# A change to a kernel

A Trainium2 kernel in raw Bass. Each change is traced through the code before it is run; then its result is given, and at the end why.

## The inputs

The reference program's inputs, by name, type and shape:

~~~text
x: float32 [50000, 128]
src: int32 [50000]
dst: int32 [50000]
edge_attr_70: float32 [50000, 70]
edge_weight: float32 [50000]
L0_gnn_W_self0: float32 [128, 128]
L0_gnn_W_neigh0: float32 [128, 128]
L0_gnn_b0: float32 [128]
L0_gnn_W_self1: float32 [128, 128]
L0_gnn_W_neigh1: float32 [128, 128]
L0_gnn_b1: float32 [128]
L1_gnn_Wf: float32 [449, 128]
L1_gnn_bf: float32 [128]
L1_gnn_Wq: float32 [128, 128]
L1_gnn_Wk: float32 [128, 128]
L1_gnn_Wa: float32 [128, 1]
L1_gnn_Wu: float32 [128, 128]
L1_gnn_bu: float32 [128]
L2_gnn_W: float32 [128, 128]
L2_gnn_b: float32 [128]
L2_gnn_bn_gamma: float32 [128]
L2_gnn_bn_beta: float32 [128]
L2_gnn_ln_gamma: float32 [128]
L2_gnn_ln_beta: float32 [128]
L3_gnn_W: float32 [3, 128, 128]
L3_gnn_b: float32 [3, 128]
~~~

## The kernel

This version passes the check below. Parts that the changes do not touch are left out, as marked.

~~~python
from contextlib import ExitStack
import concourse.bass as bass
from concourse import mybir
F32 = mybir.dt.float32
BF16 = mybir.dt.bfloat16
F16 = mybir.dt.float16
I32 = mybir.dt.int32
ALU = mybir.AluOpType
ACT = mybir.ActivationFunctionType
AX = mybir.AxisListType
P = 128
N_REAL = 50000
D = 128
TILES = 392
NP = TILES * P
STEPS = 2 * TILES
GT = 4
GROUPS = TILES // GT
RING = 7
SPARE = 16
HALF = 4
REGION = 8
SPT = 16
SLOTS = RING * GT
LANDING = 2
EA = 70
EF = 65
ZW = 130
# ... lines 29 to 34 left out
    def __init__(self, handle, base=WARM):
        self.sem, self.base = handle, base
    def at(self, n):
        return n + self.base
    def advance(self, n):
        self.base += n
class Chain:
    def __init__(self, signal, eng, rounds=0, per_round=0):
        self.counter, self.eng, self.start, self.n = signal, eng, rounds * per_round, 0
    def mark(self, ins):
        ins.then_inc(self.counter.sem, 1)
        self.n += 1
        return self.counter.at(self.start + self.n)
    def wait(self, value=None):
        self.eng.wait_ge(self.counter.sem, self.counter.at(self.start + self.n) if value is None else value)
# ... lines 50 to 59 left out
        self.step_done = sig("step_done")
# ... lines 61 to 66 left out
        self.out_ready = sig("out_ready")
# ... lines 68 to 71 left out
        self.part_ready = sig("part_ready")
# ... lines 73 to 86 left out
        self.second_add = sig("second_add")
class Program:
    pass
def rows(ap, first, tiles):
    return ap[bass.ds(first * P, tiles * P), :].rearrange("(t p) d -> p t d", p=P)
def setup(k, ctx):
    nc = k.nc
    def sb(name, shape, dt=F32):
        return ctx.enter_context(nc.sbuf_tensor(name, shape, dt))
    def sig(name, base=WARM):
        return Signal(ctx.enter_context(nc.semaphore(name)), base)
    def dram(name, shape, dt=F32):
        return nc.dram_tensor(name, shape, dt, kind="Internal").ap()
    k.ps = ctx.enter_context(nc.psum_tensor("ps", [P, 8, 512], F32))
    k.ident = sb("ident", [P, P])
# ... lines 102 to 115 left out
    k.weight = sb("weight_dst", [P, STEPS + SPT])
    k.idx = {o: sb("idx_" + o, [P, TILES + SLOTS], I32) for o in ("dst", "src")}
    k.edge_src = sb("edge_src", [P, TILES + SLOTS], I32)
    k.edge_dst = sb("edge_dst", [P, TILES + SLOTS], I32)
    k.ctl_slot = {o: sb("ctl_slot_" + o, [1, STEPS], I32) for o in ("dst", "src")}
# ... lines 121 to 134 stand in the diff
    k.z = dram("z", [NP, ZW])
    k.res = [dram(f"residual{n}", [NP, D]) for n in range(2)]
    k.elu_out = dram("elu_out", [NP, D])
    k.rec = {"dst": dram("rec_dst", [NP, 4]), "src": dram("rec_src", [NP, 2])}
    k.last_step_dram = dram("last_step", [2, 512])
    k.sp_dma = [sig(f"sp_dma{n}", 0) for n in range(RING)]
    k.pool_dma = [sig(f"pool_dma{n}", 0) for n in range(RING)]
    k.pool_pair = [sig(f"pool_pair{n}", 0) for n in range(2)]
    k.sp_second = [sig(f"sp_second{n}", 0) for n in range(RING)]
    k.sp_store = [sig(f"sp_store{n}", 0) for n in range(SPT // HALF)]
    k.act_store = [sig(f"act_store{n}", 0) for n in range(SPT // HALF)]
    k.dve_chain = sig("dve_chain")
    k.pool_pass, k.dve_pass, k.sp_pass = (ctx.enter_context(nc.semaphore(n)) for n in
# ... lines 148 to 152 left out
def constants_and_loads(k, ins):
    nc, s = k.nc, k.s
    wf = ins["L1_gnn_Wf"]
    loads = [(k.w["self0"][:, :], ins["L0_gnn_W_self0"]), (k.w["neigh0"][:, :], ins["L0_gnn_W_neigh0"]),
# ... lines 157 to 169 left out
    for name, b in biases.items():
        to = k.b_row[name] if name in k.b_row else k.b[name][:, 0, :]
        loads.append((to[:, :], b.partition_broadcast(P)))
    sp_loads = loads[len(k.act_store):]
    first = k.sp_store + k.sp_dma + k.sp_second
# ... lines 175 to 177 left out
    with ExitStack() as ctx:
        lane_i = ctx.enter_context(nc.sbuf_tensor("lane_i", [P, P], I32))
        diff_i = ctx.enter_context(nc.sbuf_tensor("diff_i", [P, P], I32))
        made = ctx.enter_context(nc.semaphore("consts_made"))
        block = ctx.enter_context(nc.Block())
        @block.sync
        def _(sp):
            for signal, (to, of) in zip(sp_signals, sp_loads):
                sp.dma_start(to, of).then_inc(signal.sem, 16)
            for signal in first:
                sp.wait_ge(signal.sem, signal.base)
        @block.scalar
        def _(act):
            for signal, (to, of) in zip(k.act_store, loads):
                act.dma_start(to, of).then_inc(signal.sem, 16)
            for signal in k.act_store:
                act.wait_ge(signal.sem, signal.base)
        @block.gpsimd
        def _(pool):
            pool.iota(lane_i[:, :], pattern=[[1, P]], base=0, channel_multiplier=0).then_inc(made, 1)
            pool.iota(diff_i[:, :], pattern=[[1, P]], base=0, channel_multiplier=-1).then_inc(made, 1)
# ... lines 199 to 226 left out
def order_edges(k, ins, starts):
    nc, s = k.nc, k.s
    keys = ("src", "dst")
    with ExitStack() as ctx:
        def sb(name, shape, dt=F32):
            return ctx.enter_context(nc.sbuf_tensor(name, shape, dt))
        def sem(name):
            return ctx.enter_context(nc.semaphore(name))
# ... lines 235 to 248 left out
        before = sb("before", [P, P], BF16)
# ... lines 250 to 262 left out
        deg_ps = [k.ps[:, 2, 0:TILES], k.ps[:, 3, 0:TILES]]
# ... lines 264 to 321 left out
        with nc.Block() as block:
            @block.vector
            def _(dve):
# ... lines 325 to 333 left out
                def group(g, half, first):
                    c = Chain(k.dve_chain, dve, g, per)
                    for q in range(GT):
# ... lines 337 to 340 left out
                        for n, o in enumerate(keys):
                            dve.wait_ge(ranks_ready.sem, ranks_ready.at(t * 2 + n + 1))
                            dve.tensor_tensor_reduce(
                                products[:, n, q, :], onehot[:, q, n, :], count_ps[o][:, 0:TILES], 1.0, 0.0,
                                ALU.mult, ALU.add, pos[:, half, n, q:q + 1]).then_inc(ranked.sem, 1)
# ... lines 346 to 370 left out
                for half in range(2):
                    group(half, half, half == 0)
                with dve.Fori(1, GROUPS // 2) as it:
                    for half in range(2):
                        group(it * 2 + half, half, False)
                dve.wait_ge(counted.sem, counted.at(TILES))
                c = Chain(k.dve_chain, dve, GROUPS, per)
# ... lines 378 to 386 stand in the diff
                k.dve_end = k.dve_chain.at(GROUPS * per + c.n)
                k.dve_total = GROUPS * per + c.n
            @block.scalar
            def _(act):
                with act.Fori(0, TILES // DEPTH) as it:
                    for b in range(DEPTH):
                        t = it * DEPTH + b
                        act.wait_ge(lane_ready.sem, lane_ready.at(t + 1))
                        for part in range(3):
                            act.activation(lane_hot[:, b, 1 + part, :], lane_hot[:, b, 0, :], ACT.Copy,
                                           scale=ew_part[part][:, bass.ds(t, 1)]).then_inc(weighted_ready.sem, 1)
# ... lines 398 to 404 stand in the diff
                    for part in range(4):
                        if part == 0:
                            pe.wait_ge(lane_ready.sem, lane_ready.at(t + 1))
                        else:
                            pe.wait_ge(weighted_ready.sem, weighted_ready.at(t * 3 + part))
                        mm = pe.matmul(deg_ps[min(part, 1)], lane_hot[:, b, part, :], onehot[:, b, 1, :],
                                       start=first and part < 2, stop=True, skip_group_check=True)
                    mm.then_inc(counted.sem, 1)
                def tile(t, b, first):
                    for n, o in enumerate(keys):
                        if not (first and b == 0):
# ... lines 416 to 419 left out
                        pe.matmul(count_ps[o][:, 0:TILES], before[:, :], onehot[:, b, n, :], start=False,
                                  stop=True, skip_group_check=True).then_inc(ranks_ready.sem, 1)
# ... lines 422 to 430 left out
            def _(pool):
                with pool.Fori(0, GROUPS // 2) as it:
                    for half in range(2):
                        g = it * 2 + half
                        pool.wait_ge(k.dve_chain.sem, k.dve_chain.at(g * 6 + 6))
# ... lines 436 to 452 left out
def tile_starts(k, keys, tile_i, bins, count_ps, starts):
    nc, s = k.nc, k.s
    LOW = 16
# ... lines 456 to 459 left out
    with ExitStack() as ctx:
        def sb(name, shape, dt=F32):
            return ctx.enter_context(nc.sbuf_tensor(name, shape, dt))
# ... lines 463 to 465 left out
        first_i, first = sb("first_i", [P, LOW], I32), sb("first_f", [P, LOW])
        counts = sb("counts", [P, 2, LOW])
        bins_f = sb("bins_f", [P, TILES + 1])
        after = sb("after", [P, 4, TILES + 1])
        ones = sb("ones_starts", [P, P])
        counted, tiles_made, starts_done = (ctx.enter_context(nc.semaphore(n)) for n in (
            "highs_lows_counted", "tiles_made", "starts_done"))
        with nc.Block() as block:
            @block.gpsimd
            def _(pool):
                pool.iota(first_i[:, :], pattern=[[1, LOW]], base=0, channel_multiplier=LOW).then_inc(tiles_made, 1)
            @block.vector
            def _(dve):
# ... lines 479 to 491 left out
                def hots(part, first):
                    for n in range(2):
                        if not first:
                            dve.wait_ge(s.step_done.sem, s.step_done.at(part * 2 + n - 1))
# ... lines 496 to 504 left out
                for n in range(2):
                    dve.wait_ge(s.step_done.sem, s.step_done.at(2 * PARTS - 1 + n))
# ... lines 507 to 511 left out
                for n in range(2):
                    for l in range(LOW):
                        if n * LOW + l >= 4:
                            dve.wait_ge(s.mm_done.sem, s.mm_done.at(n * LOW + l - 3))
                        dve.tensor_scalar(after[:, l % 4, :], bins_f[:, :], first[:, l:l + 1],
                                          counts[:, n, l:l + 1], ALU.is_gt, ALU.mult
                                          ).then_inc(s.part_ready.sem, 1)
# ... lines 519 to 523 left out
            def _(pe):
                def count(part, first):
                    for n in range(2):
                        pe.wait_ge(s.onehot_ready.sem, s.onehot_ready.at(part * 2 + n + 1))
# ... lines 528 to 532 left out
                        mm.then_inc(s.step_done.sem, 1)
# ... lines 534 to 536 left out
                for n, o in enumerate(keys):
                    for l in range(LOW):
                        pe.wait_ge(s.part_ready.sem, s.part_ready.at(n * LOW + l + 1))
                        pe.matmul(count_ps[o], ones[:, :], after[:, l % 4, :], start=(l == 0), stop=True,
                                  skip_group_check=True).then_inc(s.mm_done.sem, 1)
# ... lines 542 to 545 left out
def plan_steps(k, number, o, starts):
    nc, s = k.nc, k.s
    with ExitStack() as ctx:
        def sb(name, shape, dt=F32):
            return ctx.enter_context(nc.sbuf_tensor(f"{name}_{o}", shape, dt))
        def sem(name):
            return ctx.enter_context(nc.semaphore(f"{name}_{o}"))
        width = 4 if o == "dst" else 2
        half = STEPS // 2
        recs = sb("sorted", [P, TILES, width])
        k_i, k_f = sb("k_i", [P, STEPS], I32), sb("k_f", [P, STEPS])
# ... lines 557 to 560 left out
        index_i, index = sb("index_i", [P, 4], I32), sb("index", [P, 4])
# ... lines 562 to 566 left out
        ones = sb("ones_f", [P, P])
        ik = sb("ik", [P, STEPS])
        jk = sb("jk", [P, STEPS])
        jk128 = sb("jk128", [P, STEPS])
        row = sb("row", [1, 6, STEPS])
# ... lines 572 to 578 stand in the diff
        cols = k.rel[o]
        values = [recs[:, :, 0]] + ([recs[:, :, 2]] if o == "dst" else [])
        with nc.Block() as block:
            @block.sync
            def _(sp):
# ... lines 584 to 593 left out
            def _(pool):
                pool.iota(k_i[:, :], pattern=[[1, STEPS]], base=0, channel_multiplier=0).then_inc(iotas, 1)
                pool.iota(thr_i[:, :], pattern=[[P * P, 4]], base=P - 1, channel_multiplier=P).then_inc(iotas, 1)
                pool.iota(index_i[:, :], pattern=[[P, 4]], base=0, channel_multiplier=1).then_inc(iotas, 1)
# ... lines 598 to 600 left out
            def _(dve):
# ... lines 602 to 633 left out
                for v in range(len(values)):
                    for n, (_, size) in enumerate(CHUNKS):
                        to = (node_t, w_t)[v]
# ... lines 637 to 664 left out
                c.mark(dve.scalar_tensor_tensor(row_i[:, 2, :], row_i[:, 2, :], -float(SLOTS), row_i[:, 0, :],
                                                ALU.mult, ALU.add))
                c.wait()
                row_width = D if o == "dst" else ZW
                dve.tensor_scalar(k.ctl_slot[o][:, :], row_i[:, 2, :], float(row_width), None, ALU.mult)
                c.mark(dve.tensor_tensor(row[:, 4, :], row[:, 3, :], row[:, 0, :], ALU.mult))
                c.mark(dve.tensor_scalar(row_i[:, 1, :], row_i[:, 0, :], 2, None, ALU.arith_shift_right))
                c.wait()
                c.mark(dve.tensor_tensor(row[:, 5, :], row[:, 4, :], row[:, 2, :], ALU.add))
                dve.tensor_scalar(k.ctl_ready[o][:, :], row_i[:, 1, REGION - 1::REGION], 1.0 + LANDING, None,
                                  ALU.add)
                c.wait()
                for parity in range(2):
# ... lines 678 to 715 stand in the diff
                dve.tensor_scalar(k.ctl_free[o][:, lag:], ls_row[:, GT - 1:(GROUPS - lag) * GT:GT], 1.0, None,
                                  ALU.add)
                dve.wait_ge(loaded, 16)
                dve.tensor_copy(k.idx[o][:, 0:TILES], recs[:, :, 1])
                k.dve_chain.advance(c.n)
            @block.tensor
            def _(pe):
                pe.wait_ge(loaded, 16)
                for v, value in enumerate(values):
                    for n, (first, size) in enumerate(CHUNKS):
                        mm = pe.transpose(k.ps[0:size, v, n * P:(n + 1) * P], value[:, first:first + size],
# ... lines 727 to 739 left out
def level(k, pool, signals):
    top = max(signal.base for signal in signals)
    for signal in signals:
        if signal.base < top:
            pool.sem_inc(signal.sem, top - signal.base)
            signal.base = top
    return top
def sum_over_nodes(k, o, table, width, out, weighted=False):
# ... lines 748 to 750 left out
    turns = STEPS // SPT
    counted = (s.onehot_ready, s.step_done, s.acc_done)
    top = max(signal.base for signal in counted)
    with ExitStack() as ctx:
        def sb(name, shape, dt=F32):
            return ctx.enter_context(nc.sbuf_tensor(k.name(name), shape, dt))
        ring = sb("ring", [P, SLOTS * width])
        acc = sb("acc", [P, SPT, width])
        hot = sb("hot", [P, 2 * HALF, P])
# ... lines 760 to 764 left out
        def _(pool):
# ... lines 766 to 773 left out
            with pool.Fori(0, GROUPS // RING // 2) as pair:
                for b in range(2):
                    it = pair * 2 + b
                    for r in range(RING):
# ... lines 778 to 785 left out
                        pool.wait_ge(s.step_done.sem, s.step_done.at(free))
# ... lines 787 to 795 left out
        def _(dve):
            def onehot(step):
                q = step % SPT
                scale = (weight[:, q:q + 1], ALU.mult) if weighted else (None, ALU.bypass)
# ... lines 800 to 805 left out
            with dve.Fori(0, turns) as it:
# ... lines 807 to 810 left out
                for half in range(SPT // HALF):
                    region = {1: 2, 3: 3}.get(half)
# ... lines 813 to 826 left out
        def _(pe):
            with pe.Fori(0, turns * 2) as m:
                now = pe.snap(m * REGION + top)
                need = pe.value_load(k.ctl_ready[o][0:1, bass.ds(m, 1)], min_val=1, max_val=GROUPS + LANDING)
                places = nc.values_load_multi_w_load_instructions(
                    k.ctl_slot[o][0:1, bass.ds(m * REGION, REGION)], engines=[pe.engine], min_val=0,
                    max_val=(SLOTS - 1) * width, skip_runtime_bounds_check_because="worked out by plan_steps")[1]
# ... lines 834 to 841 left out
        def _(sp):
            with sp.Fori(0, turns) as it:
# ... lines 844 to 846 left out
                for region in range(2):
                    rows_to = nc.values_load_multi_w_load_instructions(
                        k.ctl_out[o][0:1, 0, bass.ds((it * 2 + region) * HALF, HALF)], engines=[sp.engine],
                        min_val=0, max_val=NP + SPARE * P - P, skip_runtime_bounds_check_because="worked out by plan_steps")[1]
# ... lines 851 to 862 left out
        def _(act):
# ... lines 864 to 871 left out
            with act.Fori(0, turns) as it:
# ... lines 873 to 875 left out
                for region in range(2):
                    rows_to = nc.values_load_multi_w_load_instructions(
                        k.ctl_out[o][0:1, 1, bass.ds((it * 2 + region) * HALF, HALF)], engines=[act.engine],
                        min_val=0, max_val=NP + SPARE * P - P, skip_runtime_bounds_check_because="worked out by plan_steps")[1]
# ... lines 880 to 894 left out
            for half in range(SPT // HALF):
                act.wait_ge(k.act_store[half].sem, k.act_store[half].at(turns * (HALF // 2 * 16)))
        for r in range(RING):
            k.pool_dma[r].advance(GT * 16 * (GROUPS // RING))
        for half in range(SPT // HALF):
# ... lines 900 to 909 left out
def fold_layers(k):
    nc = k.nc
    with ExitStack() as ctx:
        def sb(name, shape):
            return ctx.enter_context(nc.sbuf_tensor(name, shape, F32))
        turned = sb("turned", [P, 4, P])
        two = sb("w_two", [P, P])
        turns_done, turns_copied, two_done, two_copied, rows_done, rows_copied = (
            ctx.enter_context(nc.semaphore(n)) for n in
# ... lines 919 to 942 left out
                dve.tensor_copy(k.b_row["g0"][:, :], k.ps[:, 3, 0:P])
                dve.tensor_copy(k.b_row["g1"][:, :], k.ps[:, 4, 0:P]).then_inc(rows_copied, 1)
def graph_pass(k, table, out, out_scale, row=None, tiles=None):
    nc, s = k.nc, k.s
    o = "dst"
# ... lines 948 to 969 stand in the diff
                pool.tensor_copy(staged[:, b, :], k.idx[o][:, bass.ds(turn * SLOTS, SLOTS)]
                                 ).then_inc(s.idx_staged.sem, 1)
            def announce(rounds, r):
                pool.wait_ge(k.pool_dma[r].sem, k.pool_dma[r].at(rounds * (GT * 16)))
                pool.sem_inc(s.tiles_ready.sem, 1)
            stage(0, 0)
            with pool.Fori(0, GROUPS // RING // 2) as pair:
                for b in range(2):
                    it = pair * 2 + b
                    for r in range(RING):
# ... lines 980 to 987 left out
                        pool.wait_ge(s.step_done.sem, s.step_done.at(free))
                        pool.sem_inc(k.pool_pass, 1)
                        for q in range(r * GT, (r + 1) * GT):
                            pool.indirect_dma_start(
                                ring[:, q * D:(q + 1) * D], None, table,
                                bass.IndirectOffsetOnAxis(ap=staged[:, b, q:q + 1], axis=0)
                            ).then_inc(k.pool_dma[r].sem, 16)
            for r in range(RING - LANDING, RING):
# ... lines 996 to 1010 stand in the diff
                        dve.wait_ge(s.step_done.sem, now + (region * REGION + (half + 1) * HALF - HOTS))
                        q = region * REGION + half * HALF
# ... lines 1013 to 1025 stand in the diff
                for region in range(2):
                    places = nc.values_load_multi_w_load_instructions(
# ... lines 1028 to 1090 stand in the diff
                for n in range(UNROLL):
                    load(lap, n + LEAD)
                    store(lap, n)
            for n in range(UNROLL):
                if n + LEAD < UNROLL:
                    load(laps - 1, n + LEAD)
                store(laps - 1, n)
            for r in range(RING):
                sp.wait_ge(k.sp_second[r].sem, k.sp_second[r].at(16 * (GROUPS // RING)))
        for r in range(RING):
            k.pool_dma[r].advance(GT * 16 * (GROUPS // RING))
            k.sp_dma[r].advance(16 * loads * (GROUPS // RING))
            k.sp_second[r].advance(16 * (GROUPS // RING))
        s.idx_staged.advance(GROUPS // RING + 1)
        s.tiles_ready.advance(GROUPS + LANDING)
        s.onehot_ready.advance(STEPS // HALF)
# ... lines 1107 to 1112 stand in the diff
    @property
    def b(self):
        return self.r % 2
    @property
    def done(self):
# ... lines 1118 to 1127 left out
    def landed(self, dmas):
        return self.loop.rounds(self.loop.k.sp_dma[self.r].base, dmas, (self.n - self.r) // RING + 1)
# ... lines 1130 to 1135 left out
class Round:
    def __init__(self, k, eng, it):
        self.k, self.eng, self.it, self.known = k, eng, it, {}
# ... lines 1139 to 1144 left out
    def count(self, n):
        first = self.value("first", lambda: self.it * RING + self.k.top)
# ... lines 1147 to 1149 left out
def by_groups(k, eng, *parts):
    def turn(loop, r, ends):
        for lag, part in parts:
            n = r - lag
            if not ends or 0 <= loop.it * RING + n < GROUPS:
                part(Turn(loop, loop.it * RING + n, n % RING, loop.it + n // RING, n))
    first = Round(k, eng, 0)
# ... lines 1157 to 1162 left out
    end = Round(k, eng, GROUPS // RING)
    for r in range(max(lag for lag, _ in parts)):
        turn(end, r, True)
def node_pass(k, loads, stores, engines, tallies, used_up=()):
# ... lines 1167 to 1169 left out
    with nc.Block() as block:
        @block.sync
        def _(sp):
            def body(t):
# ... lines 1174 to 1178 left out
                for buf, table, *cols in loads:
                    c = cols[0] if cols else D
                    sp.dma_start(buf[:, t.r, :, 0:c], rows(table, t.g * GT, GT)[:, :, 0:c]
                                 ).then_inc(k.sp_dma[t.r].sem, 16)
            by_groups(k, sp, (0, body))
        @block.gpsimd
        def _(pool):
            level(k, pool, counted)
            def body(t):
                pool.wait_ge(s.out_ready.sem, t.done)
# ... lines 1189 to 1206 left out
class Norm:
    def __init__(self, k, ctx, number=0):
        self.k = k
        self.bn, self.stat, self.root_sig, self.inverse, self.scaled, self.factor = (x[number] for x in k.norm_signals)
        def sb(name, shape):
            return ctx.enter_context(k.nc.sbuf_tensor(k.name(name), shape, F32))
        self.stats, self.mv = sb("bn_stats", [P, RING, GT, 6]), sb("mean_var", [P, RING, GT, 2])
        self.root, self.scale = sb("root", [P, RING, GT]), sb("rstd", [P, RING, GT])
# ... lines 1215 to 1248 left out
    def apply(self, act, t, out, x, func):
        act.wait_ge(self.factor.sem, t.done)
        for q in range(GT):
            ins = act.activation(out[:, t.r, q, :], x[:, t.r, q, :], func, bias=self.shift[:, t.r, q:q + 1],
                                 scale=self.scale[:, t.r, q:q + 1])
# ... lines 1254 to 1257 left out
def ring_buffer(k, ctx, name, width=D):
    return ctx.enter_context(k.nc.sbuf_tensor(k.name(name), [P, RING, GT, width], F32))
def pair_buffer(k, ctx, name):
    return ctx.enter_context(k.nc.sbuf_tensor(k.name(name), [P, 2, GT, D], F32))
# ... lines 1262 to 1281 left out
def sage_pass(k, h, w_self, w_neigh, bias, out, x=None, x_out=None):
    s = k.s
    with ExitStack() as ctx:
        hb, ab = ring_buffer(k, ctx, "h"), ring_buffer(k, ctx, "agg")
        yb, ob = ring_buffer(k, ctx, "y"), ring_buffer(k, ctx, "out")
# ... lines 1287 to 1290 left out
        loads = [(hb, h), (ab, k.agg)] + ([(xb, x)] if x is not None else [])
        stores = [(ob, out)] + ([(yb, x_out)] if x is not None else [])
        def landed(eng, t):
            eng.wait_ge(k.sp_dma[t.r].sem, t.landed(len(loads)))
# ... lines 1295 to 1303 left out
            def copy(t):
                b = t.b
                act.wait_ge(s.in_t.sem, t.done)
                act.wait_ge(s.mm_done.sem, t.free)
                act.copy(h_t[:, b], bank(k, b)).then_inc(s.in_copied.sem, 1)
# ... lines 1309 to 1318 left out
            def turn(t):
                b = t.b
                landed(pe, t)
                pe.wait_ge(s.in_copied.sem, t.free)
                for q in range(GT):
                    mm = pe.transpose(bank(k, b)[:, q, :], hb[:, t.r, q, :], k.ident[:, :])
                mm.then_inc(s.in_t.sem, 1)
                pe.wait_ge(s.part_ready.sem, t.done)
                pe.wait_ge(s.h_copied.sem, t.free)
                for q in range(GT):
                    mm = pe.transpose(bank(k, 2 + b)[:, q, :], mean[:, b, q, :], k.ident[:, :])
                mm.then_inc(s.h_t.sem, 1)
# ... lines 1331 to 1342 left out
            def copy(t):
                b = t.b
                dve.wait_ge(s.h_t.sem, t.done)
                dve.wait_ge(s.mm_done.sem, t.free)
                dve.tensor_copy(a_t[:, b], bank(k, 2 + b)).then_inc(s.h_copied.sem, 1)
# ... lines 1348 to 1369 left out
def attention_pass(k, h, x, x_out, out):
    s = k.s
    with ExitStack() as ctx:
        hb, ab = ring_buffer(k, ctx, "h"), ring_buffer(k, ctx, "agg", ZW)
        xb, yb, ob = (ring_buffer(k, ctx, n) for n in ("x", "y", "out"))
# ... lines 1375 to 1377 left out
        loads = [(hb, h), (ab, k.agg_src, ZW), (xb, x)]
        def landed(eng, t):
            eng.wait_ge(k.sp_dma[t.r].sem, t.landed(len(loads)))
# ... lines 1381 to 1393 left out
            def turn(t):
                b = t.b
                landed(pe, t)
                pe.wait_ge(s.in_copied.sem, t.free)
                for q in range(GT):
                    mm = pe.transpose(bank(k, b)[:, q, :], hb[:, t.r, q, :], k.ident[:, :])
                mm.then_inc(s.in_t.sem, 1)
# ... lines 1401 to 1424 left out
        def vector(dve):
            def weigh(t):
                landed(dve, t)
                for q in range(GT):
                    ins = dve.scalar_tensor_tensor(xb[:, t.r, q, :], ab[:, t.r, q, 0:D], ab[:, t.r, q, D + 1:D + 2],
# ... lines 1430 to 1445 left out
            def copy(t):
                b = t.b
                dve.wait_ge(s.h_t.sem, t.done)
                dve.wait_ge(s.mm2_done.sem, t.free)
                dve.tensor_copy(n_t[:, b], bank(k, 2 + b)).then_inc(s.h_copied.sem, 1)
# ... lines 1451 to 1457 left out
def elu_pass(k, table, out):
    s, nc = k.s, k.nc
    with ExitStack() as ctx:
# ... lines 1461 to 1464 left out
        def vector(dve):
# ... lines 1466 to 1469 left out
            def scaled(t):
                dve.wait_ge(s.first_add.sem, t.done)
                for q in range(GT):
                    ins = dve.scalar_tensor_tensor(tb[:, t.r, q, :], ab[:, t.r, q, :],
# ... lines 1474 to 1526 left out
        def sb(name, shape):
            return ctx.enter_context(nc.sbuf_tensor(name, shape, F32))
# ... lines 1529 to 1578 left out
        eb, xb, yb, ob, zb, tb = (ring_buffer(k, ctx, n) for n in ("o", "x", "y", "out", "z", "table"))
# ... lines 1580 to 1641 left out
            def turn(t):
                pe.wait_ge(s.q_ready.sem, t.done)
                pe.wait_ge(s.in_copied.sem, t.free)
                for q in range(GT):
                    mm = pe.transpose(bank(k, t.b)[:, q, :], ob[:, t.r, q, :], k.ident[:, :])
                mm.then_inc(s.in_t.sem, 1)
# ... lines 1648 to 1664 left out
            def copy(t):
                act.wait_ge(s.in_t.sem, t.done)
                act.wait_ge(s.mm_done.sem, t.free)
                act.copy(o_t[:, t.b], bank(k, t.b)).then_inc(s.in_copied.sem, 1)
# ... lines 1669 to 1684 left out
    scale = float(D) ** -0.5
    turns = GROUPS // RING
# ... lines 1687 to 1691 left out
        def sb(name, shape, dt=F32):
            return ctx.enter_context(nc.sbuf_tensor(name, shape, dt))
# ... lines 1694 to 1703 left out
        ps = k.ps
# ... lines 1705 to 1748 left out
                def turn(t):
                    pe.wait_ge(k.pool_dma[t.r].sem, t.gathered(2 * GT))
                    pe.wait_ge(k.sp_dma[t.r].sem, t.landed(1))
                    pe.wait_ge(s.in_copied.sem, t.prior)
                    pe.wait_ge(s.nj_copied.sem, t.prior)
                    pe.wait_ge(s.ea_copied.sem, t.prior)
                    for q in range(GT):
                        cut = slice(q * P, (q + 1) * P)
                        pe.transpose(ps[:, B_NI, cut], ni[:, t.r, cut], k.ident[:, :])
                        pe.transpose(ps[:, B_NJ, cut], nj[:, t.r, cut], k.ident[:, :])
                        mm = pe.transpose(ps[0:EF, B_EA, cut], ea[:, t.r, q, 0:EF], k.ident[:, :])
                    mm.then_inc(s.in_t.sem, 1)
# ... lines 1761 to 1806 left out
                def copy(t):
                    act.wait_ge(s.in_t.sem, t.done)
                    act.copy(ni_t[:, t.r, :], ps[:, B_NI, :]).then_inc(s.in_copied.sem, 1)
                    act.copy(ea_t[0:EF, t.r, :], ps[0:EF, B_EA, :]).then_inc(s.ea_copied.sem, 1)
# ... lines 1811 to 1842 left out
                def copy(t):
                    dve.wait_ge(s.in_t.sem, t.done)
                    dve.tensor_copy(nj_t[:, t.r, :], ps[:, B_NJ, :]).then_inc(s.nj_copied.sem, 1)
                    dve.wait_ge(k.sp_dma[t.r].sem, t.landed(1))
                    dve.tensor_scalar(mask[:, t.r, :], ea[:, t.r, :, 0], 8.0, None, ALU.is_lt
                                      ).then_inc(s.mask_ready.sem, 1)
# ... lines 1849 to 1856 left out
def build(nc, ins, out, stop=None):
    k = Program()
    k.nc, k.names = nc, 0
    def name(text):
        k.names += 1
        return f"{text}_{k.names}"
# ... lines 1863 to 1896 left out
def kernel(**inputs):
# ... lines 1898 to 1901 left out
    arrays, ins = {}, {}
    for name in NAMES:
# ... lines 1904 to 1909 left out
        ins[name] = nc.dram_tensor(name, a.shape, mybir.dt.from_np(a.dtype), kind="ExternalInput").ap()
# ... lines 1911 to 1914 left out
~~~

## The check

Each version is built for the chip and then run in the instruction-level simulator with its race detector on. The run must end, and the outputs must be finite and agree with the reference within bounds. A version can fail by a data race, a semaphore race, a deadlock, NaN or inf, wrong values, a read of memory that it has not written, or a refusal by the build. The simulator fills memory that was never written with NaN and refuses most reads of bytes that still belong to an earlier tile.

## Change 1, to the kernel above

~~~diff
--- before.py
+++ after.py
@@ -121,14 +121,14 @@
     k.ctl_out = {o: sb("ctl_out_" + o, [1, 2, STEPS // 2], I32) for o in ("dst", "src")}
     k.ctl_ready = {o: sb("ctl_ready_" + o, [1, STEPS // REGION], I32) for o in ("dst", "src")}
     k.ctl_free = {o: sb("ctl_free_" + o, [1, GROUPS], I32) for o in ("dst", "src")}
-    k.ctl_step = sb("ctl_step", [1, STEPS // REGION, 3, REGION], I32)
-    k.ctl_need = sb("ctl_need", [1, STEPS // REGION, 4], I32)
+    k.ctl_step = sb("ctl_step", [1, STEPS // REGION, 2, REGION], I32)
+    k.ctl_need = sb("ctl_need", [1, STEPS // REGION, 5], I32)
+    k.ctl_added = sb("ctl_added", [1, GROUPS], I32)
     k.ctl_last = sb("ctl_last", [1, GROUPS], I32)
     k.mean_scale = sb("mean_scale", [P, TILES])
     k.dinv_w = sb("dinv_w", [P, TILES])
     k.dinv_c = sb("dinv_c", [P, TILES])
     k.inv_deg = sb("inv_deg", [P, TILES])
-    k.root_deg = sb("root_deg", [P, TILES])
     k.table = [dram(f"table{n}", [NP, D]) for n in range(2)]
     k.agg = dram("agg", [NP + SPARE * P, D])
     k.agg_src = dram("agg_src", [NP + SPARE * P, ZW])
@@ -378,9 +378,9 @@
                 c.mark(dve.tensor_scalar(k.mean_scale[:, :], deg_ps[0], 1.0, None, ALU.max))
                 c.mark(dve.tensor_scalar(k.dinv_w[:, :], deg_ps[1], 1.0, None, ALU.add))
                 c.mark(dve.tensor_scalar(k.dinv_c[:, :], deg_ps[0], 1.0, None, ALU.add))
-                c.mark(dve.tensor_scalar(k.root_deg[:, :], deg_ps[0], 1.0, None, ALU.add))
-                c.wait()
-                dve.reciprocal(k.inv_deg[:, :], k.root_deg[:, :])
+                c.mark(dve.tensor_scalar(k.inv_deg[:, :], deg_ps[0], 1.0, None, ALU.add))
+                c.wait()
+                dve.reciprocal(k.inv_deg[:, :], k.inv_deg[:, :])
                 dve.reciprocal(k.mean_scale[:, :], k.mean_scale[:, :])
                 dve.reciprocal(k.dinv_w[:, :], k.dinv_w[:, :])
                 c.mark(dve.reciprocal(k.dinv_c[:, :], k.dinv_c[:, :]))
@@ -398,7 +398,6 @@
                 act.wait_ge(k.dve_chain.sem, k.dve_end)
                 act.activation(k.dinv_w[:, :], k.dinv_w[:, :], ACT.Sqrt)
                 act.activation(k.dinv_c[:, :], k.dinv_c[:, :], ACT.Sqrt)
-                act.activation(k.root_deg[:, :], k.root_deg[:, :], ACT.Sqrt)
             @block.tensor
             def _(pe):
                 def degrees(t, b, first):
@@ -572,7 +571,8 @@
         row_i = sb("row_i", [1, 3, STEPS], I32)
         ls_row = sb("ls_row", [1, 512])
         trash_i = sb("trash_i", [1, STEPS], I32)
-        tile_row = sb("tile_row", [1, 4, STEPS], I32)
+        tile_row = sb("tile_row", [1, 3, STEPS], I32)
+        half_row, half_i = sb("half_row", [1, 2, STEPS // HALF]), sb("half_i", [1, 2, STEPS // HALF], I32)
         full_row = sb("full_row", [1, 2, GROUPS], I32)
         loaded, iotas, ready, transposed, copied = (sem(n) for n in ("recs", "iotas_p", "chosen_r", "trans", "copied"))
         summed, last_ready, last_out, last_in = (sem(n) for n in ("summed", "last_r", "last_out", "last_in"))
@@ -678,38 +678,47 @@
                     dve.tensor_scalar(k.ctl_out[o][:, parity, :], row[:, 5, parity::2], float(P), None, ALU.mult)
                 if o == "dst":
                     by_region = "a (m q) -> a m q"
+                    halves = STEPS // HALF
                     c.mark(dve.tensor_copy(tile_row[:, 0, :], jk[0:1, :]))
                     c.mark(dve.tensor_copy(full_row[:, 0, :], starts[0:1, GT::GT]))
                     c.wait()
                     c.mark(dve.tensor_scalar(tile_row[:, 1, :], tile_row[:, 0, :], 7, None, ALU.bitwise_and))
-                    c.mark(dve.tensor_scalar(tile_row[:, 2, :], tile_row[:, 0, :], float(-(-65536 // SLOTS)), None,
-                                             ALU.mult))
-                    c.mark(dve.tensor_scalar(tile_row[:, 3, :], tile_row[:, 0, :], 2, None, ALU.arith_shift_right))
+                    c.mark(dve.tensor_scalar(tile_row[:, 2, 0:halves], tile_row[:, 0, HALF - 1::HALF], 2, None,
+                                             ALU.arith_shift_right))
                     c.mark(dve.tensor_scalar(full_row[:, 1, :], full_row[:, 0, :], 7, None, ALU.arith_shift_right))
                     c.wait()
-                    c.mark(dve.tensor_scalar(tile_row[:, 2, :], tile_row[:, 2, :], 16, None, ALU.arith_shift_right))
-                    dve.tensor_tensor(k.ctl_last[:, :], full_row[:, 1, :], k_f[0:1, GT:TILES + 1:GT], ALU.add)
+                    c.mark(dve.tensor_tensor(k.ctl_last[:, :], full_row[:, 1, :], k_f[0:1, GT:TILES + 1:GT], ALU.add))
                     dve.tensor_scalar(k.ctl_step[:, :, 1, :],
                                       tile_row[:, 1, :].rearrange(by_region, q=REGION), 512.0, None, ALU.mult)
+                    group = tile_row[:, 2, 0:halves]
                     for part in range(2):
-                        dve.tensor_scalar(k.ctl_need[:, :, 1 + part], tile_row[:, 3, part * HALF + HALF - 1::REGION],
-                                          1.0, None, ALU.add)
+                        dve.tensor_scalar(k.ctl_need[:, :, 1 + part], group[:, part::2], 1.0, None, ALU.add)
                     dve.tensor_copy(k.ctl_need[:, :, 0], k.ctl_ready[o][:, :])
-                    dve.memset(k.ctl_need[:, :, 3], 0)
                     dve.tensor_copy(k.ctl_step[:, :, 0, :], k.ctl_slot[o][:, :].rearrange(by_region, q=REGION))
+                    new, slot = half_row[:, 0, :], half_row[:, 1, :]
+                    part_i, turn_i = half_i[:, 0, :], half_i[:, 1, :]
+                    dve.memset(new[:, 0:1], 0.0)
+                    c.mark(dve.tensor_tensor(new[:, 1:], group[:, 1:], group[:, 0:halves - 1], ALU.not_equal))
+                    c.mark(dve.tensor_scalar(part_i, group, float(RING - 2), None, ALU.add))
                     c.wait()
-                    c.mark(dve.scalar_tensor_tensor(tile_row[:, 2, :], tile_row[:, 2, :], -float(SLOTS),
-                                                    tile_row[:, 0, :], ALU.mult, ALU.add))
+                    c.mark(dve.scalar_tensor_tensor(new, group, 2.0, new, ALU.is_ge, ALU.mult))
+                    c.mark(dve.tensor_scalar(turn_i, part_i, float(-(-65536 // RING)), None, ALU.mult))
                     c.wait()
-                    c.mark(dve.tensor_scalar(tile_row[:, 2, :], tile_row[:, 2, :], float(-SLOTS), float(D), ALU.add,
-                                             ALU.mult))
+                    c.mark(dve.tensor_scalar(turn_i, turn_i, 16, None, ALU.arith_shift_right))
                     c.wait()
-                    c.mark(dve.tensor_tensor(tile_row[:, 3, 1:STEPS], tile_row[:, 2, 1:STEPS],
-                                             row[:, 0, 0:STEPS - 1], ALU.mult))
-                    c.mark(dve.tensor_copy(tile_row[:, 3, 0:1], tile_row[:, 2, 0:1]))
+                    c.mark(dve.scalar_tensor_tensor(slot, turn_i, -float(RING), part_i, ALU.mult, ALU.add))
                     c.wait()
-                    dve.tensor_scalar(k.ctl_step[:, :, 2, :], tile_row[:, 3, :].rearrange(by_region, q=REGION),
-                                      float(SLOTS * D), None, ALU.add)
+                    c.mark(dve.scalar_tensor_tensor(slot, slot, -float(RING), new, ALU.add, ALU.mult))
+                    c.wait()
+                    for part in range(2):
+                        dve.tensor_scalar(k.ctl_need[:, :, 3 + part], slot[:, part::2], float(RING), float(GT * D),
+                                          ALU.add, ALU.mult)
+                    c.mark(dve.tensor_scalar(full_row[:, 0, 0:GROUPS - 2], k.ctl_last[:, 1:GROUPS - 1], 2, None,
+                                             ALU.arith_shift_right))
+                    c.wait()
+                    dve.tensor_scalar(k.ctl_added[:, 0:GROUPS - 2], full_row[:, 0, 0:GROUPS - 2], 1.0, None, ALU.add)
+                    for part in range(2):
+                        dve.memset(k.ctl_added[:, GROUPS - 2 + part:GROUPS - 1 + part], halves + 1 + part)
                 dve.wait_ge(last_in, 16)
                 lag = SLOTS // GT
                 dve.memset(k.ctl_free[o][:, 0:lag], 0)
@@ -948,22 +957,23 @@
     HOTS = 2 * REGION
     UNROLL = 2 * RING
     LEAD = 5
+    BLOCK = GT * D
     laps = GROUPS // UNROLL
     loads = 1 if tiles is None else 2
-    seeded, finished = s.part_ready, s.out_ready
+    seeded, finished, added = s.part_ready, s.out_ready, s.second_add
     top = s.step_done.base
     with ExitStack() as ctx:
         def sb(name, shape, dt=F32):
             return ctx.enter_context(nc.sbuf_tensor(k.name(name), shape, dt))
         ring = sb("ring", [P, (SLOTS + 1) * D])
         hot = sb("hot", [P, HOTS, P])
-        own = sb("own", [P, (SLOTS + 1) * D])
-        seed = sb("seed", [P, RING, GT, D]) if tiles is not None else None
-        ob = sb("out", [P, RING, GT, D])
+        seed = sb("seed", [P, RING, GT, D])
+        sums, addend, total = (sb(n, [P, (RING + 1) * BLOCK]) for n in ("sums", "addend", "total"))
         staged = sb("staged", [P, 2, SLOTS], I32)
-        zeroed = ctx.enter_context(nc.semaphore(k.name("zeroed")))
         opened = ctx.enter_context(nc.semaphore(k.name("opened")))
         block = ctx.enter_context(nc.Block())
+        def block_of(buf, r):
+            return buf[:, r * BLOCK:(r + 1) * BLOCK].rearrange("p (t d) -> p t d", t=GT)
         @block.gpsimd
         def _(pool):
             def stage(turn, b):
@@ -996,15 +1006,16 @@
                 announce(GROUPS // RING, r)
         @block.vector
         def _(dve):
-            dve.memset(own[:, SLOTS * D:], 0.0).then_inc(zeroed, 1)
+            for buf in (sums, addend):
+                dve.memset(buf[:, RING * BLOCK:], 0.0)
             with dve.Fori(0, STEPS // HOTS) as it:
                 now = dve.snap(it * HOTS + top)
                 step = dve.snap(it * HOTS)
                 for region in range(2):
                     need = nc.values_load_multi_w_load_instructions(
                         k.ctl_need[0:1, bass.ds(it * 2 + region, 1), :].rearrange("a m c -> a (m c)"),
-                        engines=[dve.engine], min_val=0, max_val=STEPS,
-                        skip_runtime_bounds_check_because="worked out by plan_steps, and masked below")[1]
+                        engines=[dve.engine], min_val=0, max_val=RING * BLOCK,
+                        skip_runtime_bounds_check_because="worked out by plan_steps, waits are masked below")[1]
                     dve.wait_ge(s.tiles_ready.sem, s.tiles_ready.at(need[0] & 1023))
                     for half in range(2):
                         dve.wait_ge(seeded.sem, seeded.at(need[1 + half] & 1023))
@@ -1013,13 +1024,18 @@
                         dve.tensor_tensor(hot[:, q:q + HALF, :], k.iota[:, :].unsqueeze(1).to_broadcast([P, HALF, P]),
                                           k.rel[o][:, bass.ds(step + q, HALF)].unsqueeze(2).to_broadcast([P, HALF, P]),
                                           ALU.is_equal).then_inc(s.onehot_ready.sem, 1)
+                        at = bass.ds(need[3 + half], BLOCK)
+                        dve.tensor_tensor(total[:, at], sums[:, at], addend[:, at], ALU.add).then_inc(added.sem, 1)
+            for g in range(GROUPS - 2, GROUPS):
+                dve.wait_ge(finished.sem, finished.at(g + 1))
+                dve.tensor_tensor(block_of(total, g % RING), block_of(sums, g % RING), block_of(addend, g % RING),
+                                  ALU.add).then_inc(added.sem, 1)
         @block.tensor
         def _(pe):
             for b in range(8):
                 mm = pe.matmul(k.ps[:, b, 0:D], k.ident[:, :], k.ident[:, :], start=True, stop=True,
                                skip_group_check=True)
             mm.then_inc(opened, 1)
-            pe.wait_ge(zeroed, 1)
             flat = k.ps.rearrange("p b d -> p (b d)")
             with pe.Fori(0, STEPS // HOTS) as it:
                 hots = pe.snap(it * (HOTS // HALF) + s.onehot_ready.base)
@@ -1028,63 +1044,68 @@
                         k.ctl_step[0:1, bass.ds(it * 2 + region, 1), :, :].rearrange("a m c q -> a (m c q)"),
                         engines=[pe.engine], min_val=0, max_val=SLOTS * D,
                         skip_runtime_bounds_check_because="worked out by plan_steps")[1]
-                    slots, banks, owns = (places[n * REGION:(n + 1) * REGION] for n in range(3))
+                    slots, banks = places[:REGION], places[REGION:]
                     for q in range(REGION):
                         if q % HALF == 0:
                             pe.wait_ge(s.onehot_ready.sem, hots + (region * 2 + q // HALF + 1))
-                        to = flat[:, bass.ds(banks[q], D)]
-                        pe.matmul(to, k.ident[:, :], own[:, bass.ds(owns[q], D)], start=False, stop=True,
-                                  skip_group_check=True)
-                        pe.matmul(to, hot[:, region * REGION + q, :], ring[:, bass.ds(slots[q], D)], start=False,
-                                  stop=True, skip_group_check=True).then_inc(s.step_done.sem, 1)
-        def landed(eng, lap, n):
-            eng.wait_ge(k.sp_dma[n % RING].sem, k.sp_dma[n % RING].at((lap * 2 + n // RING + 1) * (16 * loads)))
+                        pe.matmul(flat[:, bass.ds(banks[q], D)], hot[:, region * REGION + q, :],
+                                  ring[:, bass.ds(slots[q], D)], start=False, stop=True,
+                                  skip_group_check=True).then_inc(s.step_done.sem, 1)
         @block.scalar
         def _(act):
+            def constants(lap, n):
+                for q in range(GT):
+                    ins = act.activation(block_of(addend, n % RING)[:, q, :], row[:, :], ACT.Copy,
+                                         scale=k.dinv_c[:, bass.ds((lap * UNROLL + n) * GT + q, 1)])
+                return ins
             def begin(lap, n):
-                landed(act, lap, n)
-                for q in range(GT):
-                    of = row[:, :] if tiles is None else seed[:, n % RING, q, :]
-                    ins = act.activation(k.ps[:, (n % 2) * GT + q, 0:D], of, ACT.Copy,
-                                         scale=k.root_deg[:, bass.ds((lap * UNROLL + n) * GT + q, 1)])
-                ins.then_inc(seeded.sem, 1)
+                r = n % RING
+                act.wait_ge(k.sp_dma[r].sem, k.sp_dma[r].at((lap * 2 + n // RING + 1) * (16 * loads)))
+                first = (n % 2) * GT
+                act.copy(k.ps[:, first:first + GT, 0:D], seed[:, r]).then_inc(seeded.sem, 1)
             def end(lap, n):
                 full = act.value_load(k.ctl_last[0:1, bass.ds(lap * UNROLL + n, 1)], min_val=0, max_val=STEPS)
                 act.wait_ge(s.step_done.sem, s.step_done.at(full))
                 r = n % RING
                 act.wait_ge(k.sp_second[r].sem, k.sp_second[r].at((lap * 2 + n // RING) * 16))
                 for q in range(GT):
-                    ins = act.activation(ob[:, r, q, :], k.ps[:, (n % 2) * GT + q, 0:D], ACT.Copy,
+                    ins = act.activation(block_of(sums, r)[:, q, :], k.ps[:, (n % 2) * GT + q, 0:D], ACT.Copy,
                                          scale=out_scale[:, bass.ds((lap * UNROLL + n) * GT + q, 1)])
                 ins.then_inc(finished.sem, 1)
                 act.wait_ge(finished.sem, finished.at(lap * UNROLL + n + 1))
             act.wait_ge(opened, 1)
             for n in range(2):
                 begin(0, n)
+            if tiles is None:
+                constants(0, 0)
+            def turn(lap, n, more):
+                end(lap, n)
+                if more > 1:
+                    begin(lap, n + 2)
+                if more and tiles is None:
+                    constants(lap, n + 1)
             with act.Fori(0, laps - 1) as lap:
                 for n in range(UNROLL):
-                    end(lap, n)
-                    begin(lap, n + 2)
+                    turn(lap, n, 2)
             for n in range(UNROLL):
-                end(laps - 1, n)
-                if n + 2 < UNROLL:
-                    begin(laps - 1, n + 2)
+                turn(laps - 1, n, UNROLL - 1 - n)
         @block.sync
         def _(sp):
             def load(lap, n):
                 r = n % RING
                 sp.wait_ge(finished.sem, finished.at(lap * UNROLL + (n - RING + 1)))
                 sp.sem_inc(k.sp_pass, 1)
-                of = rows(table, (lap * UNROLL + n) * GT, GT)
-                sp.dma_start(own[:, r * GT * D:(r + 1) * GT * D].rearrange("p (t d) -> p t d", t=GT), of
-                             ).then_inc(k.sp_dma[r].sem, 16)
+                at = (lap * UNROLL + n) * GT
+                sp.dma_start(seed[:, r], rows(table, at, GT)).then_inc(k.sp_dma[r].sem, 16)
                 if tiles is not None:
-                    sp.dma_start(seed[:, r], rows(tiles, (lap * UNROLL + n) * GT, GT)).then_inc(k.sp_dma[r].sem, 16)
+                    sp.dma_start(block_of(addend, r), rows(tiles, at, GT)).then_inc(k.sp_dma[r].sem, 16)
             def store(lap, n):
                 r = n % RING
-                sp.wait_ge(finished.sem, finished.at(lap * UNROLL + n + 1))
+                turns = sp.value_load(k.ctl_added[0:1, bass.ds(lap * UNROLL + n, 1)], min_val=1, max_val=STEPS)
+                sp.wait_ge(added.sem, added.at(turns))
                 sp.sem_inc(k.sp_pass, 1)
-                sp.dma_start(rows(out, (lap * UNROLL + n) * GT, GT), ob[:, r]).then_inc(k.sp_second[r].sem, 16)
+                sp.dma_start(rows(out, (lap * UNROLL + n) * GT, GT), block_of(total, r)
+                             ).then_inc(k.sp_second[r].sem, 16)
             for n in range(LEAD):
                 load(0, n)
             with sp.Fori(0, laps - 1) as lap:
@@ -1107,6 +1128,7 @@
         s.step_done.advance(STEPS)
         seeded.advance(GROUPS)
         finished.advance(GROUPS)
+        added.advance(STEPS // HALF + 2)
 class Turn:
     def __init__(self, loop, g, r, it, n):
         self.loop, self.g, self.r, self.it, self.n = loop, g, r, it, n
~~~

### Trace

1. Hunks in order.
   - setup: `ctl_step` 3→2 planes, `ctl_need` 4→5 columns, new `ctl_added`; `root_deg` goes.
   - order_edges: `inv_deg` is inverted in place; one Sqrt goes.
   - plan_steps: `tile_row` 4→3 rows, new `half_row`/`half_i`; block offsets go into `ctl_need` columns 3 and 4, counts into `ctl_added`.
   - graph_pass buffers: `own`, `ob` and semaphore `zeroed` go; `seed` is always made; `sums`, `addend`, `total` have 8 blocks each, block 7 spare.
   - DVE: memsets of the spare blocks, one add per half, two tail adds.
   - PE: the identity matmul and the `zeroed` wait go.
   - ACT: the seed comes from the table, plus `constants`.
   - SP: loads retargeted; stores wait on `added`. `added` advances at the end.

2. Shapes. STEPS=784, halves=196, regions=98, GROUPS=98, laps=7. `tile_row[:, 0, HALF - 1::HALF]` gives 196 entries; `group[:, part::2]` gives 98, matching `ctl_need[:, :, 1 + part]`. The largest offset is 7·512=3584, and 3584+512=4096 is the buffer width, so the access stays inside.

3. Is the modulo exact? `part_i`=group+5, at most 102. 102·9363=955026, below 2^24; shifted right by 16 it is 14, and 102−98=4=(97−2)%7. For group 2: 7·9363=65541, shift gives 1, slot 0. `new`=0 gives (0+7)·512=3584, the spare block. Correct.

4. Can a half skip a group? Four steps raise the tile by at most four, so the group rises by at most one. `ctl_last[g+1]` is the first step of group g+2, and its half is that value >>2. `ctl_added` is that plus 1, hence the right count for groups 0..95. The last two hold 197 and 198; 196+2=198 matches `added.advance(STEPS // HALF + 2)`.

5. Planning chain. The unmarked memset of `new[:, 0:1]` precedes two marked instructions and a `c.wait()`. `turn_i`, `slot`, `new` and `full_row` are each marked and waited before their next read. This closes.

6. Arithmetic. The old result was out_scale·(root·x+own+sum); the new one is out_scale·(own+sum)+addend. With `inv_deg` as scale, root·inv_deg equals `dinv_c`, used by `constants`; with `dinv_c`, root·dinv_c is 1, matching plain `tiles`. The call sites are left out. The opening matmuls still set the written bits, ACT writes do not change them, and `start=False` adds to the seed, as the Trainium skill describes for PSUM.

7. Is `sums` ready when group G−2 is added? DVE waits `seeded.at(need[1 + half])`, that is G+1. `begin(G)` follows `end(G-2)`, which itself waits `finished.at(lap * UNROLL + n + 1)`. `constants(G-2)` was issued in turn G−3, before the `end(G-2)` activations. With tiles, `begin(G-2)` waited both loads on `sp_dma`. Ordered.

8. Can load(n+5) overwrite `addend` of group n−2 before its add? Its own wait is only `finished` of n−2. SP, however, has already passed store(n−1), which waits `added` for n−1, a later add. Load 7 at n=2 follows store(1), so add 0 is done. Program order on SP closes this.

9. Can `constants(n+1)` overwrite the addend of group n−6? It follows `end(n)`, which waited `step_done.at(full)`. Those steps needed hots issued after the first half of group n−4, where add(n−6) sits. Closed.

10. `total` and `sums` reuse: `end(n)` waits `sp_second` for store n−7 before writing `sums`, and add(n) follows it through `begin(n+2)` or the tail wait. Closed.

11. Deadlock? store(n−1) needs DVE at group n+1, hence load(n+1); loads run to n+4 by then. `end(n)` needs store(n−7), whose add came at group n−5. The tail adds wait finished 97 and 98, which depend on earlier stores only. No cycle.

12. Spare block. `dve.memset(buf[:, RING * BLOCK:], 0.0)` carries no increment. Half 0 has group 0, so `need[3]`=3584, and the first add reads `sums` and `addend` exactly there. What lies between? `tiles_ready` comes from Pool and `seeded` from ACT, neither depending on the memset. The step_done waits for the first four halves ask top−12, top−8, top−4 and top, already met. Only the hot `tensor_tensor` intervenes, and its increment is not waited on by DVE.

13. Does engine order alone suffice? The Trainium skill's VectorE page says the drain does not make a same-engine read-after-write safe without a semaphore, though one intervening DVE op removed the measured staleness. The hot op is such an intervening op, so on silicon the value is probably right. The check has a race detector, however, and the printed planning code puts `c.mark`/`c.wait` before each dependent DVE read; even ACT waits its own `finished` before rewriting a bank. The removed `zeroed` was the memset's own completion signal. Successive adds also rewrite the spare `total` block without a wait.

14. Space. The three 16384-byte buffers replace two of 14848 and 14336; total residency cannot be formed from the printed lines. Five values per `ctl_need` load are odd where four were used; no printed line limits the count.

15. Weighing. Indices, counts, reuse and values close. The unsignalled memset read by the same engine in half 0 is met on every schedule, if the detector demands a semaphore there. The forecast is a data race on the spare block of `sums` and `addend`, with a pass the close alternative.

Verdict before the run: it fails with a data race (chance of passing: 45 in 100).

### Result

The version failed with a data race.

~~~text
RaceCondition: Single-core race (core 0)
READ(sums_97) without proper synchronization with prior op WRITE(sums_97) which is DVE instruction #18381, but this READ is only synchronized with DVE instructions through #18380.
Prior Instruction I-16224 : DVE Memset out=[dt.float32@sums_97_set+3584:[[4096, 128], [1, 512]]] mode=Const constant=0 
Current Instruction I-16270 : DVE TensorTensor out=[dt.float32@total_99_set:R[DVE_tmp_16277][[4096, 128], [1, 512]]] in=[dt.float32@sums_97_set:R[DVE_tmp_16273][[4096, 128], [1, 512]], dt.float32@addend_98_set:R[DVE_tmp_16275][[4096, 128], [1, 512]]] op=AluOpType.add  update:S[second_add]++1
~~~

## Trying a fix

Steps 12, 13 and 15 found it: the message's I-16224 is the unsignalled memset of `sums_97` at 3584, and I-16270 the first add reading it. Both memsets need counting and waiting. Step 13's unwaited rewrites of spare `total` need a wait on `added`.

~~~diff
--- before.py
+++ after.py
@@ -971,4 +971,5 @@
         sums, addend, total = (sb(n, [P, (RING + 1) * BLOCK]) for n in ("sums", "addend", "total"))
         staged = sb("staged", [P, 2, SLOTS], I32)
+        zeroed = ctx.enter_context(nc.semaphore(k.name("zeroed")))
         opened = ctx.enter_context(nc.semaphore(k.name("opened")))
         block = ctx.enter_context(nc.Block())
@@ -1008,5 +1009,6 @@
         def _(dve):
             for buf in (sums, addend):
-                dve.memset(buf[:, RING * BLOCK:], 0.0)
+                dve.memset(buf[:, RING * BLOCK:], 0.0).then_inc(zeroed, 1)
+            dve.wait_ge(zeroed, 2)
             with dve.Fori(0, STEPS // HOTS) as it:
                 now = dve.snap(it * HOTS + top)
@@ -1025,4 +1027,5 @@
                                           k.rel[o][:, bass.ds(step + q, HALF)].unsqueeze(2).to_broadcast([P, HALF, P]),
                                           ALU.is_equal).then_inc(s.onehot_ready.sem, 1)
+                        dve.wait_ge(added.sem, added.at(it * (HOTS // HALF) + (region * 2 + half)))
                         at = bass.ds(need[3 + half], BLOCK)
                         dve.tensor_tensor(total[:, at], sums[:, at], addend[:, at], ALU.add).then_inc(added.sem, 1)
~~~

The wait for 2 on `zeroed` covers both memsets before any add, and one semaphore replaces the one that the change removed. The wait on `added` asks only for adds already issued, so it cannot deadlock provided `second_add` enters at its base. It also orders the spare writes of `total`. The new risks are one more register expression and a second fault, such as in the planned offsets or the unseen call sites; both look smaller than the chance of a pass. Chance of passing: 77 in 100.

The patched version passed the check.

The run confirms that the patched version passes the check; it was not run on a chip. Waiting for both memsets through `zeroed` cures the reported fault and keeps the whole change. The wait on `added` makes each add in the loop wait for the one before; no run tested that hunk alone, so its need is not proven.

## Why change 1 failed

The rule comes from the message: queue order on one engine does not make a read follow an earlier write. `tiles_ready`, `seeded` and the already met `step_done` waits do not follow from the memsets. Before the change `.then_inc(zeroed, 1)` and `pe.wait_ge(zeroed, 1)` protected the block, whose reader was PE.

A stale read here would change no stored result: an add at offset 3584 writes only the spare block of `total`, and each `store` reads `block_of(total, r)` with `r` from 0 to 6. As for the read itself, the Trainium skill's VectorE page says the drain does not make such a read safe, but that one intervening DVE op removed the staleness in its measured cases. Between the `sums` memset and the add stand the `addend` memset and the hot op.

The trace in hindsight. The forecast was right, and step 12 with step 13 decided it: an unsignalled memset, a read by the same engine in half 0, and no wait between that covers it.

One statement in step 12 is false for the pair reported: "Only the hot `tensor_tensor` intervenes". For the `sums` memset, the `addend` memset intervenes as well, so two DVE compute instructions lie between; for `addend` the words hold.

The result settles the "if the detector demands a semaphore there" of step 15: it does, even on one engine. Step 13 also noted adds rewriting the spare `total` block "without a wait". The patched version waits on `added` before each add in the loop; no run shows whether that was a fault by itself. Steps 6 and 14 left call sites and total space open; the pass of the patched version answers both.

To carry over. When an instruction reads what an earlier instruction of the same engine wrote in the same Block, check that a wait covering that write, or an explicit drain, precedes the read. The wait may be on the write's own increment or, as for the unmarked memset of `new[:, 0:1]` in `plan_steps`, on that of a later compute instruction of the same engine. For such a read, queue order, or another compute instruction in between, does not satisfy this race detector.
